# A change to a kernel

A Trainium2 kernel in raw Bass. Each change is traced through the code before it is run; then its result is given, and at the end why.

## The inputs

From the reference program:

~~~python
kernel_name = 'mk_metaformer_d1_conv_nchw384_r4_7182b7'
~~~

The reference program's inputs, by name, type and shape:

~~~text
x: float32 [32, 96, 56, 56]
L0_conv_Wf: float32 [384, 96]
L0_conv_bf: float32 [384]
L0_conv_Wv: float32 [384, 96]
L0_conv_bv: float32 [384]
L0_conv_Wp: float32 [96, 384]
L0_conv_bp: float32 [96]
L0_conv_sim_alpha: float32 [1]
L0_conv_sim_beta: float32 [1]
L0_ffn_W1: float32 [384, 96]
L0_ffn_b1: float32 [384]
L0_ffn_W2: float32 [96, 384]
L0_ffn_b2: float32 [96]
~~~

## The kernel

This version passes the check below. Parts that the changes do not touch are left out, as marked.

~~~python
import numpy as np
import concourse.bass as bass
from concourse import mybir
from contextlib import ExitStack
IMAGES, C, SIDE = 32, 96, 56
PIX = SIDE * SIDE
QS = SIDE // 2
QN = QS * QS
HEADS, HD, CENTERS = 8, 48, 16
D = HEADS * HD
HM = HEADS * CENTERS
ROWS_T = 4
T = QS // ROWS_T
TN = ROWS_T * QS
PW = QS // 4
AREA = PW * PW
HALF = PIX // 2
TA = 4
NA, NB = TA * TN, (T - TA) * TN
GROUPS, GSIZE = 5, IMAGES // 5
GQ = GSIZE * 4
XB = 4
BODY = 2 * XB
BODIES = GQ // BODY
F = 4 * C
FC = F // 128
G1, G2 = F // GROUPS, C // GROUPS
HT = QN // 2
BTILES = 6
EPS_C, EPS_T, EPS_Q, QB = 1e-6, 1e-5, 1e-5, 128.0
QCLIP = float(np.float32(QB - EPS_Q))
NORM_FLOOR = 1e-24
LOADS = 14
POOL_SETS = 7
DVE_SUMS, DVE_SIGNS, DVE_ALL = 4, 20, 24
CONSTS = {}
def shape_constants():
    parts = {"ident": np.eye(128), "ones": np.ones((128, 128))}
    j, m = np.meshgrid(np.arange(HM), np.arange(HM), indexing="ij")
    same = j // CENTERS == m // CENTERS
    parts["first"] = np.where(same & (j < m), 1.0, 0.0) - np.eye(HM)
    p = np.arange(128)
    parts["head_of_row"] = np.stack([p < HD, (p >= HD) & (p < 2 * HD)], 1)
    parts["bias_part"] = np.stack([p == C, p == C + 1], 1)
    parts["last_row"] = np.stack([p == C, p == C], 1)
    at = 0
    for name, a in parts.items():
        CONSTS[name] = (at, a.shape[1])
        at += a.shape[1]
    return np.concatenate([a.astype(np.float32) for a in parts.values()], 1)
SHAPE_CONSTANTS = shape_constants()
def build(nc, x, Wf, bf, Wv, bv, Wp, bp, alpha, beta, W1, b1, W2, b2, consts, out):
    f32, f16, bf16 = mybir.dt.float32, mybir.dt.float16, mybir.dt.bfloat16
    ALU, ACT, AX = mybir.AluOpType, mybir.ActivationFunctionType, mybir.AxisListType
    ctx = ExitStack()
    with ctx:
        def sb(name, shape, dt=f32):
            return ctx.enter_context(nc.sbuf_tensor(name, shape, dt))
        def sem(name):
            return ctx.enter_context(nc.semaphore(name))
        ps = ctx.enter_context(nc.psum_tensor("ps", [128, 8, 512], f32))
        xbuf = sb("xbuf", [C, XB, HALF])
        tok = sb("tok", [C + 2, GQ, 2, QN], f16)
        xnT = sb("xnT", [TN, 4, T, C + 1])
        xn = sb("xn", [C + 1, 2, QN])
        cenx = sb("cenx", [C + 1, 4, CENTERS])
        cbd = sb("cbd", [C, 2, 4, 2, CENTERS])
        csq = sb("csq", [C, 2, HM])
        cn2 = sb("cn2", [HM, 2])
        cinv = sb("cinv", [HM, 2])
        qT = sb("qT", [HM, C + 1])
        Q = sb("Q", [C + 1, 2, HM])
        sq = sb("sq", [TN, T, D])
# ... lines 74 to 97 left out
        ident16 = sb("ident16", [128, 128], bf16)
        first16 = sb("first16", [HM, HM], bf16)
        halfpow = sb("halfpow", [128, HM])
        wf = sb("wf", [C, 4, C + 1])
        wfT = sb("wfT", [C + 1, D])
        V = sb("V", [C + 1, 4, 2, C + 1])
        b1h = sb("b1h", [C + 2, F], f16)
# ... lines 105 to 109 left out
        alphac, betac = sb("alphac", [HM, 1]), sb("betac", [TN, 1])
        def const(name, rows=128):
            at, n = CONSTS[name]
            return cst[0:rows, at:at + n]
        def bank(b, rows, n, at=0):
            return ps[0:rows, b, at:at + n]
        def pair(b, rows, n):
            return ps[0:rows, b:b + 2, :].rearrange("p b n -> p (b n)")[:, 0:n]
        ident, ones = const("ident"), const("ones")
# ... lines 119 to 126 left out
        def early(rows, *shape):
            n = int(np.prod(shape))
            a = y32.rearrange("p q n -> p (q n)")[0:rows, room[0]:room[0] + n]
            room[0] += n
            names = "abc"[:len(shape)]
            return a.rearrange(f"p ({' '.join(names)}) -> p {' '.join(names)}", **dict(zip(names, shape)))
        wv, wp = early(C, 4, C + 1), early(C, D)
        wph = early(C, 4, 2, C)
        w1, gt1, w2, gt2 = early(G1, GROUPS, C), early(G1, GROUPS, C), early(G2, GROUPS, F), early(G2, GROUPS, F)
        b1s, b1l = early(C + 2, F), early(C + 2, F)
        NAMES = """x_side x_T x_stats x_sum x_dif x_half x_d2 x_v x_var x_rstd x_shift x_norm0 x_norm xn_ps0 xn_ps xn_copied0 xn_copied cen_x cen_f cen_bd
            cen_sq q_ps cen_n2 cen_inv q_scaled q_T q_done s_ps n2_done n2_floor n_newton0 n_square0 n_part0 n_factor0 n_newton1
            n_square1 n_part1 n_slope1 n_curve1 n_factor1 n_inverse cos_done sig_done top_done eq_done
            eqT_ps eqT_copied first_ps sim_done simT_ps0 simT_ps simT_copied0 simT_copied u_ps u_done a_ps a_rden a_done o_ps0 o_ps t_done
            t_T t_stats t_sum t_dif t_half t_d2 t_v t_var t_rstd t_shift t_norm0 t_norm n_ps0 n_ps n_hi0 n_hi n_lo0 n_lo y_clip final""".split()
        S = {n: sem("s_" + n) for n in NAMES}
# ... lines 143 to 151 left out
        w_loaded, pe_set, dve_set, pool_set = sem("w_loaded"), sem("pe_set"), sem("dve_set"), sem("pool_set")
        BANKS = ((0, TA, 0, NA, "0"), (TA, T, NA, QN, ""))
        def reached(eng, s, n):
            if n > 0:
                eng.wait_ge(s, n)
        def done(eng, name, q):
            reached(eng, S[name], q + 1)
        X, M, A, R = 4, 3, 2, 0
        FFN, FINAL, FILL = "ffn", "final", "fill"
        def pipeline(eng, g, part, steps):
            left_out = {"first": FINAL, "middle": None, "last": FFN}[part]
            steps = [s[:3] for s in steps if (left_out is None or left_out not in s) and (part == "last" or FILL not in s)]
            def slots(js, body, runs):
                for j in js:
                    for phase, lag, step in steps:
                        d = j - lag + phase
                        if runs(j - lag, d):
                            step(d % BODY, g * GQ + body * BODY + d, body * BODY + d, g * BODIES + body + d // BODY)
            if part == "last":
                slots(range(BODY + 1), 0, lambda n, d: n >= 0 and d < BODY)
                return
            slots(range(-X if part == "first" else 0, BODY), 0, lambda n, d: d >= 0 and (n >= 0 or part == "first"))
            for b in range(1, BODIES):
                slots(range(BODY), b, lambda n, d: True)
            slots([BODY], BODIES - 1, lambda n, d: n < BODY)
# ... lines 177 to 188 left out
        def in_tail(place):
            return range(4 * place, 4 * place + 4) if place < GQ // 4 else ()
        def y_tile(k, place):
            return y32[0:C, bass.ds(place, 1), k % 2 * HT:(k % 2 + 1) * HT].rearrange("c a n -> c (a n)")
        def image_rows(k, lo=0, n=QS):
            v = xbuf[:, k // 2, :].rearrange("c (r w) -> c r w", w=SIDE)
            return v[:, lo:lo + n, k % 2 * QS:(k % 2 + 1) * QS]
        def heads(ap):
            return ap.rearrange("p (h m) -> p h m", m=CENTERS)
        def over_centers(ap):
            return ap.unsqueeze(2).broadcast_to([TN, T * HEADS, CENTERS])
        block = ctx.enter_context(nc.Block())
        @block.sync
        def _(sp):
            per_row = [(cst[:, :], consts), (w1[:, :, :], W1[0:G1 * GROUPS, :].rearrange("(g r) c -> r g c", g=GROUPS)),
                       (w2[:, :, :], W2[0:G2 * GROUPS, :].rearrange("(g r) f -> r g f", g=GROUPS)),
                       (wf[:, :, 0:C], Wf.rearrange("(k r) c -> r k c", k=4)),
                       (wv[:, :, 0:C], Wv.rearrange("(k r) c -> r k c", k=4)),
                       (wf[:, :, C:C + 1], bf.rearrange("(k r a) -> r k a", k=4, a=1)),
                       (wv[:, :, C:C + 1], bv.rearrange("(k r a) -> r k a", k=4, a=1)),
                       (wp[:, :], Wp),
                       (b1s[C:C + 1, :], b1.rearrange("(a f) -> a f", a=1)),
# ... lines 211 to 220 left out
            def half(a, image, j):
                return a[bass.ds(image + j // 2, 1), j % 2, :, :].rearrange("a c n -> c (a n)")
            def load(src, image, j):
                sp.dma_start(xbuf[:, j, :], half(src, image, j)).then_inc(x_in[j], 16)
            def store(image, j):
                sp.dma_start(half(o_half, image, j), xbuf[:, j, :]).then_inc(t_out[j], 16)
            def load_t(image, j):
                sp.dma_start(fin[:, j % 2, :], half(o_half, image, j)).then_inc(f_in[j % 2], 16)
# ... lines 229 to 251 left out
            def group(g, part):
                for b in range(BODIES - 1):
                    body(g, b, part, False)
                body(g, BODIES - 1, part, True)
# ... lines 256 to 276 left out
        def _(pool):
            nc.gpsimd.memset(halfpow[:, :], -0.5).then_inc(pool_set, 1)
            nc.gpsimd.memset(xnT[:, :, :, C:C + 1], 1.0).then_inc(pool_set, 1)
            nc.gpsimd.memset(nT[:, :, :, C:C + 2], 1.0).then_inc(pool_set, 1)
            nc.gpsimd.memset(w1T[:, :], 0.0).then_inc(pool_set, 1)
            nc.gpsimd.memset(w2T[:, :, :], 0.0).then_inc(pool_set, 1)
            nc.gpsimd.memset(gam[:, :, :], 0.0).then_inc(pool_set, 1)
            nc.gpsimd.memset(uT[:, :, :, :], 0.0).then_inc(pool_set, 1)
            pool.wait_ge(pool_set, POOL_SETS)
            def means(a, at):
                return a[:, :, at:at + 2].rearrange("p t j -> p j t")
            def moments(s, eps):
                def step(k, q, place, use):
                    b = k % 2
                    a, w = st[s][:, b, :, :], mo[s][:, b, :, :]
                    done(pool, s + "_stats", q)
                    done(pool, s + "_norm", q - 2)
                    nc.gpsimd.tensor_tensor(w[:, 0:4:2, :], means(a, 1), means(a, 4), ALU.add).then_inc(S[s + "_sum"], 1)
                    nc.gpsimd.tensor_tensor(w[:, 1, :], a[:, :, 1], a[:, :, 4], ALU.subtract).then_inc(S[s + "_dif"], 1)
                    done(pool, s + "_sum", q)
                    nc.gpsimd.tensor_scalar(w[:, 6, :], w[:, 2, :], 1.0 / C, eps, ALU.mult, ALU.add).then_inc(S[s + "_v"], 1)
                    done(pool, s + "_dif", q)
                    nc.gpsimd.tensor_scalar(w[:, 3:5, :], w[:, 0:2, :], -0.5, 0.0, ALU.mult, ALU.add)\
                        .then_inc(S[s + "_half"], 1)
                    done(pool, s + "_half", q)
                    nc.gpsimd.tensor_tensor(w[:, 5, :], w[:, 4, :], w[:, 4, :], ALU.mult).then_inc(S[s + "_d2"], 1)
                    done(pool, s + "_v", q)
                    done(pool, s + "_d2", q)
                    nc.gpsimd.tensor_tensor(w[:, 7, :], w[:, 5, :], w[:, 6, :], ALU.add).then_inc(S[s + "_var"], 1)
                    done(pool, s + "_var", q)
                    nc.gpsimd.tensor_tensor(w[:, 8, :], w[:, 7, :], halfpow[0:TN, 0:T], ALU.pow).then_inc(S[s + "_rstd"], 1)
                    done(pool, s + "_rstd", q)
                    nc.gpsimd.tensor_tensor(w[:, 9, :], w[:, 3, :], w[:, 8, :], ALU.mult).then_inc(S[s + "_shift"], 1)
                return step
            def center_squares(k, q, place, use):
                b = k % 2
                done(pool, "cen_bd", q)
                done(pool, "q_ps", q - 2)
                v = cbd[:, b, :, :, :].rearrange("c k h m -> c (k h m)")
                nc.gpsimd.tensor_tensor(csq[:, b, :], v, v, ALU.mult).then_inc(S["cen_sq"], 1)
            def norm_guess(k, q, place, use):
                done(pool, "n2_done", q)
                nc.gpsimd.tensor_scalar(n2c[:, :], n2[:, :], NORM_FLOOR, 0.0, ALU.max, ALU.add).then_inc(S["n2_floor"], 1)
                done(pool, "n2_floor", q)
                done(pool, "cos_done", q - 1)
                i32 = mybir.dt.int32
                nc.gpsimd.tensor_scalar(ninv[:, :].bitcast(i32), n2c[:, :].bitcast(i32), -0.5, float(0x5F3759DF),
                                        ALU.mult, ALU.add).then_inc(S["n_newton0"], 1)
            def newton(k, q, place, use):
                done(pool, "n_newton0", q)
                nc.gpsimd.tensor_tensor(ny2[:, :], ninv[:, :], ninv[:, :], ALU.mult).then_inc(S["n_square0"], 1)
                done(pool, "n_square0", q)
                nc.gpsimd.tensor_tensor(nxy[:, :], ny2[:, :], n2c[:, :], ALU.mult).then_inc(S["n_part0"], 1)
                done(pool, "n_part0", q)
                nc.gpsimd.tensor_scalar(nxy[:, :], nxy[:, :], -0.5, 1.5, ALU.mult, ALU.add).then_inc(S["n_factor0"], 1)
                done(pool, "n_factor0", q)
                nc.gpsimd.tensor_tensor(ninv[:, :], ninv[:, :], nxy[:, :], ALU.mult).then_inc(S["n_newton1"], 1)
            def cubic(k, q, place, use):
# ... lines 335 to 338 left out
                done(pool, "n_part1", q)
                nc.gpsimd.tensor_scalar(ny2[:, :], nxy[:, :], 0.375, -1.25, ALU.mult, ALU.add).then_inc(S["n_slope1"], 1)
                done(pool, "n_slope1", q)
                nc.gpsimd.tensor_tensor(nxy[:, :], ny2[:, :], nxy[:, :], ALU.mult).then_inc(S["n_curve1"], 1)
                done(pool, "n_curve1", q)
                nc.gpsimd.tensor_scalar(nxy[:, :], nxy[:, :], 1.0, 1.875, ALU.mult, ALU.add).then_inc(S["n_factor1"], 1)
                done(pool, "n_factor1", q)
                nc.gpsimd.tensor_tensor(ninv[:, :], ninv[:, :], nxy[:, :], ALU.mult).then_inc(S["n_inverse"], 1)
            def center_norms(k, q, place, use):
                b = k % 2
                done(pool, "cen_n2", q)
                done(pool, "q_done", q - 2)
                nc.gpsimd.tensor_tensor(cinv[:, b:b + 1], cn2[:, b:b + 1], halfpow[0:HM, 0:1], ALU.pow).then_inc(S["cen_inv"], 1)
            def marks(k, q, place, use):
                done(pool, "top_done", q)
                done(pool, "eqT_ps", q - 1)
                nc.gpsimd.tensor_tensor(heads(eq[:, :]), heads(sig[:, k % 2, :]), over_centers(top[:, :]), ALU.subtract)\
                    .then_inc(S["eq_done"], 1)
            def clipped(g, part):
                def step(k, q, place, use):
                    if isinstance(place, int) and place == 0:
                        pool.wait_ge(g_bound, 2 * g)
                    for d in in_tail(place) if part == "last" else (place,):
                        y = y32[0:C, bass.ds(d, 1), :].rearrange("c a n -> c (a n)")
                        nc.gpsimd.tensor_scalar(y, y, bound[0:C, 0:1], bound[0:C, 1:2], ALU.min, ALU.max)\
                            .then_inc(S["y_clip"], 1)
                return step
            def attention(g, part):
                return [(X, 1, moments("x", EPS_C)), (M, 1, norm_guess), (M, 1, newton), (M, 1, cubic),
                         (X, 1, center_squares), (R, 0, clipped(g, part), FINAL), (X, 1, center_norms),
                        (A, 0, marks), (R, 0, moments("t", EPS_T), FFN)]
            def group(g, part):
                pipeline(pool, g, part, attention(g, part))
                def middle_chunk(k, i, place):
                    reached(pool, b_gelu, i + 1)
                    reached(pool, by_ps, i - 2)
                    nc.gpsimd.tensor_copy(ghi[:, k % 3, HT:2 * HT], gel[:, k % 3, HT:2 * HT]).then_inc(b_mid, 1)
                second_pass(pool, g, [(0, middle_chunk)])
# ... lines 377 to 381 left out
        def _(act):
            def normalise(s, b0, part):
                t0, t1, _, _, end = BANKS[part]
                def step(k, q, place, use):
                    if part == 0:
                        done(act, s + "_shift", q)
                        if s == "x":
                            done(act, "u_ps", q - 4)
                        else:
                            done(act, "n_ps", q - 2)
                    m = mo[s][:, k % 2, :, :]
                    for t in range(t0, t1):
                        dst = xnT[:, k % 4, t, 0:C] if s == "x" else nT[:, k % 2, t, 0:C]
                        ins = nc.scalar.activation(dst, bank(b0 + part, TN, C, (t - t0) * C), ACT.Identity,
                                                   bias=m[:, 9, t:t + 1], scale=m[:, 8, t:t + 1])
                    ins.then_inc(S[s + "_norm" + end], 1)
                return step
# ... lines 399 to 404 left out
            def copy_x(part):
                _, _, lo, hi, end = BANKS[part]
                def step(k, q, place, use):
                    done(act, "xn_ps" + end, q)
                    if part == 0:
                        done(act, "s_ps", q - 2)
                    nc.scalar.copy(xn[:, k % 2, lo:hi], bank(part, C + 1, hi - lo))\
                        .then_inc(S["xn_copied" + end], 1)
                return step
            def squares(t0, t1):
                def step(k, q, place, use):
                    if t0 == 0:
                        done(act, "n2_done", q - 1)
                    for t in range(t0, t1):
                        reached(act, f_ps, q * T + t + 1)
                        nc.scalar.activation(sq[:, t, :], bank(2 + t % 2, TN, D), ACT.Square).then_inc(f_sq, 1)
                return step
            def sigmoid(k, q, place, use):
                done(act, "cos_done", q)
                done(act, "sim_done", q - 2)
                nc.scalar.activation(sig[:, k % 2, :], cosb[:, :], ACT.Sigmoid, bias=betac[:, :]).then_inc(S["sig_done"], 1)
# ... lines 426 to 430 left out
            def copy_sim(part):
                _, _, lo, hi, end = BANKS[part]
                def step(k, q, place, use):
                    done(act, "simT_ps" + end, q)
                    if part == 0:
                        done(act, "o_ps", q - 1)
                    nc.scalar.copy(simT[:, lo:hi], bank(4 + part, HM, hi - lo)).then_inc(S["simT_copied" + end], 1)
                return step
            def n_high(half, part):
                _, _, lo, hi, end = BANKS[half]
                def step(k, q, place, use):
                    done(act, "n_ps" + end, q)
                    if part != "first" and half == 0:
                        done(act, "final", q - GQ)
                    o = tok[:, bass.ds(place, 1), 0, lo:hi].rearrange("p a n -> p (a n)")
                    nc.scalar.copy(o, bank(6 + half, C + 2, hi - lo)).then_inc(S["n_hi" + end], 1)
                return step
            def attention(part):
                return [(R, 1, normalise("t", 6, 1), FFN), (A, 1, copy_sim(0)), (R, 1, n_high(0, part), FFN),
                        (A, 1, copy_sim(1)), (R, 1, n_high(1, part), FFN), (X, 1, normalise("x", 0, 0)),
                        (X, 1, normalise("x", 0, 1)), (X, 1, copy_x(0)), (X, 1, copy_x(1)),
                        (A, 0, sigmoid), (M, 0, squares(0, 2)), (X, 0, gather), (M, 0, squares(2, 5)),
                        (A, 0, copy_eq), (M, 0, squares(5, 7)), (R, 0, normalise("t", 6, 0), FFN)]
            act.wait_ge(w_loaded, 16 * LOADS)
            def group(g, part):
                pipeline(act, g, part, attention(part))
                if part != "first":
                    for i in range(2):
                        act.wait_ge(f_out[i], g * (16 * GSIZE))
                def gelu(k, i, place):
                    reached(act, bh_ps, i + 1)
# ... lines 462 to 482 left out
        def _(dve):
            count = [0]
            def step(ins):
                count[0] += 1
                ins.then_inc(dve_set, 1)
                dve.wait_ge(dve_set, count[0])
# ... lines 489 to 507 left out
                step(v.tensor_scalar(wph[:, :, h, :], wpT, const("head_of_row", C)[:, h:h + 1], None, ALU.mult))
# ... lines 509 to 517 left out
            for i in range(2):
                step(v.tensor_copy(V[:, 2 * i:2 * i + 2, :, 0:C],
                                   bank(4 + i, C + 1, 4 * C).rearrange("c (k h o) -> c k h o", k=2, h=2)))
            step(v.tensor_copy(w1T[0:C, 0:G1 * GROUPS], bank(6, C, G1 * GROUPS)))
            step(v.tensor_copy(w2T[:, :, 0:G2 * GROUPS],
                               bank(7, 128, FC * C).rearrange("f (c o) -> f c o", c=FC)[:, :, 0:G2 * GROUPS]))
            assert count[0] == DVE_ALL
# ... lines 525 to 527 left out
            def stats(s, b0, g=0):
                def step(k, q, place, use):
                    if s == "t" and place == 0 and g > 0:
                        second_scale(g)
                    done(dve, s + "_T", q)
                    done(dve, s + "_rstd", q - 2)
                    for t in range(T):
                        src = bank(b0, TN, C, t * C) if t < TA else bank(b0 + 1, TN, C, (t - TA) * C)
                        last_one = v.bn_stats(st[s][:, k % 2, t, :], src)
                    last_one.then_inc(S[s + "_stats"], 1)
                return step
            def pooled(k, q, place, use):
                done(dve, "xn_copied", q)
                done(dve, "u_done", q - 4)
                blocks = xn[:, k % 2, :].rearrange("c (a r b w) -> c a b r w", a=4, r=PW, b=4)
                v.tensor_reduce(cenx[:, k % 4, :].rearrange("c (a b) -> c a b", a=4), blocks, AX.XY, ALU.add)\
                    .then_inc(S["cen_x"], 1)
            def centers(k, q, place, use):
                done(dve, "cen_f", q)
                done(dve, "q_ps", q - 2)
                f = bank(0, C, 4 * CENTERS).rearrange("r (k m) -> r k m", k=4)
                mask = const("head_of_row", C)
                v.tensor_tensor(cbd[:, k % 2, :, :, :], f.unsqueeze(2).broadcast_to([C, 4, 2, CENTERS]),
                                mask.unsqueeze(1).unsqueeze(3).broadcast_to([C, 4, 2, CENTERS]), ALU.mult)\
                    .then_inc(S["cen_bd"], 1)
            def center_floor(k, q, place, use):
                done(dve, "q_ps", q)
                done(dve, "cen_inv", q - 2)
                v.tensor_scalar(cn2[:, k % 2:k % 2 + 1], bank(0, HM, 1, 64), NORM_FLOOR * AREA * AREA, None, ALU.max)\
                    .then_inc(S["cen_n2"], 1)
            def q_scaled(k, q, place, use):
                done(dve, "cen_inv", q)
                v.tensor_scalar(qT[:, :], bank(0, HM, C + 1, 128), cinv[:, k % 2:k % 2 + 1], alphac[:, :],
                                ALU.mult, ALU.mult).then_inc(S["q_scaled"], 1)
            def q_placed(k, q, place, use):
                done(dve, "q_T", q)
                done(dve, "s_ps", q - 2)
                v.tensor_copy(Q[:, k % 2, :], bank(0, C + 1, HM, 256)).then_inc(S["q_done"], 1)
            def norms(t0, t1):
                def step(k, q, place, use):
                    reached(dve, f_sq, q * T + t1)
                    if t0 == 0:
                        done(dve, "n2_floor", q - 1)
                    ins = v.reduce_sum(n2[:, t0 * HEADS:t1 * HEADS],
                                       sq[:, t0:t1, :].rearrange("p t (h d) -> p (t h) d", d=HD), AX.X)
                    if t1 == T:
                        ins.then_inc(S["n2_done"], 1)
                return step
            def cosine(k, q, place, use):
# ... lines 577 to 581 left out
            def maxima(k, q, place, use):
                done(dve, "sig_done", q)
                v.tensor_reduce(top[:, :], heads(sig[:, k % 2, :]), AX.X, ALU.max).then_inc(S["top_done"], 1)
            def masked(k, q, place, use):
                done(dve, "first_ps", q)
# ... lines 587 to 589 left out
            def summed(k, q, place, use):
                done(dve, "u_ps", q)
                done(dve, "a_ps", q - 1)
                sums = cenx[:, k % 4, :].unsqueeze(1).broadcast_to([C + 1, HEADS, CENTERS])
                v.scalar_tensor_tensor(uT[:, :, 0, :], sums, 1.0 / AREA, heads(bank(4, C + 1, HM)), ALU.mult, ALU.add)\
                    .then_inc(S["u_done"], 1)
            def denominators(k, q, place, use):
                done(dve, "a_ps", q)
                v.reciprocal(rden[:, :], bank(5, HM, 1, C)).then_inc(S["a_rden"], 1)
            def shares(k, q, place, use):
                done(dve, "a_rden", q)
                done(dve, "o_ps", q - 1)
                v.tensor_scalar(aggp[:, :], bank(5, HM, C), rden[:, :], None, ALU.mult).then_inc(S["a_done"], 1)
            def residual(half):
                _, _, lo, hi, end = BANKS[half]
                def step(k, q, place, use):
                    done(dve, "o_ps" + end, q)
                    o = bank(4 + half, C, hi - lo).rearrange("c (r w) -> c r w", w=QS)
                    t = image_rows(k, lo // QS, (hi - lo) // QS)
                    ins = v.scalar_tensor_tensor(t, o, bpc[:, :], t, ALU.add, ALU.add)
                    if half == 1:
                        ins.then_inc(S["t_done"], 1)
                return step
            def n_low(half):
                _, _, lo, hi, end = BANKS[half]
                def step(k, q, place, use):
                    done(dve, "n_hi" + end, q)
                    high, low = (tok[:, bass.ds(place, 1), i, lo:hi].rearrange("p a n -> p (a n)") for i in range(2))
                    v.tensor_tensor(low, bank(6 + half, C + 2, hi - lo), high, ALU.subtract).then_inc(S["n_lo" + end], 1)
                return step
            def h_largest(u0, u1):
                def step(k, q, place, use):
                    for u in range(u0, u1):
                        reached(dve, h_ps, q * (2 * FC) + u + 1)
                        o = hmax[:, bass.ds(place * (2 * FC) + u, 1)]
                        v.tensor_reduce(o, bank(6 + u % 2, 128, HT), AX.X, ALU.max, apply_absolute_value=True)\
                            .then_inc(h_max, 1)
                    if u1 == 2 * FC and place == GQ - 1:
                        reached(dve, h_max, (q + 1) * (2 * FC))
                        largest(hmax[:, :], 0, 128)
                return step
# ... lines 631 to 647 left out
            def finish(part):
                def one(k, q, place, use):
                    if k % 2 == 0:
                        dve.wait_ge(f_in[k // 2 % 2], use * 32 + (k // 4 + 1 - 2 * BODIES) * 16)
                    done(dve, "y_clip", q - GQ)
                    t = fin[:, k // 2 % 2, k % 2 * QN:(k % 2 + 1) * QN]
                    v.scalar_tensor_tensor(t, y_of(place), scale[0:C, 1:2], t, ALU.mult, ALU.add).then_inc(S["final"], 1)
                def step(k, q, place, use):
                    for d in in_tail(place):
                        one(d % BODY, GROUPS * GQ + d, d, GROUPS * BODIES + d // BODY)
                return step if part == "last" else one
            def attention(g, part):
                return [(M, 1, norms(TA, T)), (R, 1, n_low(0), FFN), (R, 1, n_low(1), FFN), (A, 1, summed),
                         (R, 1, h_largest(0, 2), FFN), (A, 1, denominators), (A, 1, shares),
                         (R, 1, h_largest(2, 3), FFN), (R, 1, h_largest(3, 4), FFN),
                         (X, 1, pooled), (R, 1, h_largest(4, 5), FFN), (M, 1, cosine), (X, 1, centers), (A, 1, residual(0)),
                         (R, 1, h_largest(5, 6), FFN), (A, 1, residual(1)), (X, 1, center_floor),
                         (A, 0, maxima), (X, 1, q_scaled), (R, 0, stats("t", 6, g), FFN),
                         (X, 1, q_placed), (M, 0, norms(0, TA)),
                         (X, 0, stats("x", 0)), (A, 0, masked), (R, 0, finish(part), FINAL)]
# ... lines 668 to 694 left out
        def _(pe):
            mm, tr = nc.tensor.matmul, nc.tensor.transpose
            pe.wait_ge(w_loaded, 16 * LOADS)
            pe.wait_ge(dve_set, DVE_SUMS)
            mm(bank(0, G1, GROUPS), ones[0:G1, 0:G1], wsum1[:, :], start=True, stop=True)
            mm(bank(1, G2, GROUPS), ones[0:G2, 0:G2], wsum2[:, :], start=True, stop=True)
            for k in range(4):
                tr(bank(2, C + 1, C, k * C), wf[:, k, :], ident[0:C, 0:C])
                ins = tr(bank(3, C, C, k * C), wp[:, k * C:(k + 1) * C], ident[0:C, 0:C])
            ins.then_inc(pe_set, 1)
            pe.wait_ge(dve_set, DVE_SIGNS)
            for k in range(4):
                mm(bank(4 + k // 2, C + 1, 2 * C, k % 2 * 2 * C), wv[:, k, :],
                   wph[:, k, :, :].rearrange("r h o -> r (h o)"), start=True, stop=True)
            for g in range(GROUPS):
                tr(bank(6, C, G1, g * G1), w1[:, g, :], ident[0:G1, 0:G1])
                for c in range(FC):
                    ins = tr(bank(7, 128, G2, c * C + g * G2), w2[:, g, c * 128:(c + 1) * 128], ident[0:G2, 0:G2])
            ins.then_inc(pe_set, 1)
            pe.wait_ge(dve_set, DVE_ALL)
            def tile_bank(b0, rows, n, t):
                return bank(b0, rows, n, t * n) if t < TA else bank(b0 + 1, rows, n, (t - TA) * n)
            def to_tokens(s, b0, g=0):
                def step(k, q, place, use):
                    if s == "x":
                        done(pe, "x_side", q)
                        done(pe, "q_done", q - 1)
                    else:
                        done(pe, "t_done", q + 1 - k % 2)
                        reached(pe, h_max, q * (2 * FC))
                        if place == 0 and g > 0:
                            second_largest(g)
                            pe.wait_ge(g_eps, 2 * g)
                    for t in range(T):
                        if s == "x":
                            src = xq[:, k % 2, t * TN:(t + 1) * TN]
                        else:
                            src = xbuf[:, k // 2, k % 2 * QN + t * TN:k % 2 * QN + (t + 1) * TN]
                        ins = tr(tile_bank(b0, TN, C, t), src, ident[0:C, 0:C])
                    ins.then_inc(S[s + "_T"], 1)
                return step
            def x_back(part):
                t0, t1, _, _, end = BANKS[part]
                def step(k, q, place, use):
                    done(pe, "x_norm" + end, q)
                    for t in range(t0, t1):
                        ins = tr(bank(part, C + 1, TN, (t - t0) * TN), xnT[:, k % 4, t, :], ident[0:TN, 0:TN])
                    ins.then_inc(S["xn_ps" + end], 1)
                return step
            def centers(k, q, place, use):
                done(pe, "cen_x", q)
                done(pe, "xn_copied", q)
                for c in range(4):
                    ins = mm(bank(0, C, CENTERS, c * CENTERS), wfT[:, c * C:(c + 1) * C], cenx[:, k % 4, :],
                             start=True, stop=True)
                ins.then_inc(S["cen_f"], 1)
            def center_products(k, q, place, use):
                done(pe, "cen_bd", q)
                done(pe, "cen_sq", q)
                mm(bank(0, HM, 1, 64), csq[:, k % 2, :], ones[0:C, 0:1], start=True, stop=True)
                n = 2 * CENTERS
                for c in range(4):
                    ins = mm(ps[c * n:(c + 1) * n, 0, 128:128 + C + 1],
                             cbd[:, k % 2, c, :, :].rearrange("r h m -> r (h m)"), wf[:, c, :], start=True, stop=True)
                ins.then_inc(S["q_ps"], 1)
            def unread(n):
                for _ in range(n):
                    mm(bank(6, 128, 256), ident, cst[:, 0:256], start=True, stop=True)
            def fill(n):
                def step(k, q, place, use):
                    unread(n)
                return step
            def end_of_group(g):
                def step(k, q, place, use):
                    if q == g * GQ + GQ - 1 + X:
                        reached(pe, h_max, (g + 1) * (GQ * 2 * FC) - 1)
                        unread(4)
                return step
            def q_back(k, q, place, use):
                done(pe, "q_scaled", q)
                tr(bank(0, C + 1, HM, 256), qT[:, :], ident).then_inc(S["q_T"], 1)
            def features(t0, t1):
                def step(k, q, place, use):
                    if t0 == 0:
                        done(pe, "cos_done", q - 1)
                    for t in range(t0, t1):
                        if t in (0, TA):
                            done(pe, "xn_copied0" if t == 0 else "xn_copied", q)
                        if t >= 2:
                            reached(pe, f_sq, q * T + t - 1)
                        mm(bank(2 + t % 2, TN, D), xn[:, k % 2, t * TN:(t + 1) * TN], wfT[:, :], start=True, stop=True)\
                            .then_inc(f_ps, 1)
                return step
# ... lines 788 to 808 left out
                def step(k, q, place, use):
                    done(pe, "sim_done", q)
                    for t in range(t0, t1):
                        ins = tr(tile_bank(4, HM, TN, t), sim[:, k % 2, t * HM:(t + 1) * HM], ident[0:TN, 0:TN])
                    ins.then_inc(S["simT_ps" + end], 1)
# ... lines 814 to 829 left out
            def spread(part):
                _, _, lo, hi, end = BANKS[part]
                def step(k, q, place, use):
                    done(pe, "a_done", q)
                    mm(bank(4 + part, C, hi - lo), aggp[:, :], simT[:, lo:hi], start=True, stop=True)\
                        .then_inc(S["o_ps" + end], 1)
                return step
            def t_back(part):
                t0, t1, _, _, end = BANKS[part]
                def step(k, q, place, use):
                    done(pe, "t_norm" + end, q)
                    for t in range(t0, t1):
                        ins = tr(tile_bank(6, C + 2, TN, t), nT[:, k % 2, t, :], ident[0:TN, 0:TN])
                    ins.then_inc(S["n_ps" + end], 1)
# ... lines 844 to 850 left out
            def hidden_tiles(u0, u1):
                def step(k, q, place, use):
                    for u in range(u0, u1):
                        if u < 2:
                            done(pe, "n_lo0" if u == 0 else "n_lo", q)
                        if u >= 2:
                            reached(pe, h_max, q * (2 * FC) + u - 1)
                        hidden(bank(6 + u % 2, 128, HT), place, u // FC, u % FC).then_inc(h_ps, 1)
                return step
            def attention(g):
                return [(M, 1, scores), (A, 1, sim_back(0)), (R, 1, t_back(0), FFN), (A, 1, sim_back(1)),
                        (R, 1, t_back(1), FFN), (A, 1, aggregate), (R, 1, hidden_tiles(0, 2), FFN), (A, 1, fill(2), FILL), (A, 1, project),
                        (X, 1, fill(2), FILL),
                        (X, 1, x_back(0)), (R, 1, hidden_tiles(2, 4), FFN), (X, 1, x_back(1)),
                        (R, 1, hidden_tiles(4, 5), FFN), (A, 1, spread(0)), (R, 1, hidden_tiles(5, 6), FFN),
                        (X, 1, centers), (A, 1, spread(1)), (M, 0, features(0, 1)), (X, 1, center_products), (X, 1, end_of_group(g), FFN),
                        (M, 0, features(1, 2)), (R, 0, to_tokens("t", 6, g), FFN), (M, 0, features(2, 4)),
                        (X, 1, q_back), (M, 0, features(4, 6)), (A, 0, marks_back), (X, 0, to_tokens("x", 0)),
                        (M, 0, features(6, 7)), (A, 0, find_first)]
            def column_to_row(n, i):
                pe.wait_ge(g_max, n)
                tr(bank(7, 1, 128), gam[:, i, 0:1], ident).then_inc(g_T, 1)
            def row_to_column(n, i):
                pe.wait_ge(g_row, n)
# ... lines 875 to 908 left out
INPUTS = ["x"] + ["L0_conv_" + n for n in ("Wf", "bf", "Wv", "bv", "Wp", "bp", "sim_alpha", "sim_beta")] \
    + ["L0_ffn_" + n for n in ("W1", "b1", "W2", "b2")]
def kernel(**inputs):
# ... lines 912 to 916 left out
    args = [nc.dram_tensor(n, a.shape, mybir.dt.from_np(a.dtype), kind="ExternalInput").ap() for n, a in arrays.items()]
    args.append(nc.dram_tensor("out_0", (IMAGES, C, SIDE, SIDE), mybir.dt.float32, kind="ExternalOutput").ap())
# ... lines 919 to 922 left out
~~~

## The check

Each version is built for the chip and then run in the instruction-level simulator with its race detector on. The run must end, and the outputs must be finite and agree with the reference within bounds. A version can fail by a data race, a semaphore race, a deadlock, NaN or inf, wrong values, a read of memory that it has not written, or a refusal by the build. The simulator fills memory that was never written with NaN and refuses most reads of bytes that still belong to an earlier tile.

## Change 1, to the kernel above

~~~diff
--- before.py
+++ after.py
@@ -31,8 +31,8 @@
 QCLIP = float(np.float32(QB - EPS_Q))
 NORM_FLOOR = 1e-24
 LOADS = 14
-POOL_SETS = 7
-DVE_SUMS, DVE_SIGNS, DVE_ALL = 4, 20, 24
+POOL_SETS = 8
+DVE_SUMS, DVE_SIGNS, DVE_ALL = 4, 20, 26
 CONSTS = {}
 def shape_constants():
     parts = {"ident": np.eye(128), "ones": np.ones((128, 128))}
@@ -63,10 +63,12 @@
         tok = sb("tok", [C + 2, GQ, 2, QN], f16)
         xnT = sb("xnT", [TN, 4, T, C + 1])
         xn = sb("xn", [C + 1, 2, QN])
-        cenx = sb("cenx", [C + 1, 4, CENTERS])
-        cbd = sb("cbd", [C, 2, 4, 2, CENTERS])
-        csq = sb("csq", [C, 2, HM])
+        cenx = sb("cenx", [C + 1, 4, 3, CENTERS])
+        cenr = sb("cenr", [C + 1, HM])
+        qU = sb("qU", [HM, C + 1])
+        cprod = sb("cprod", [HM, C + 1])
         cn2 = sb("cn2", [HM, 2])
+        cfl = sb("cfl", [HM, 2])
         cinv = sb("cinv", [HM, 2])
         qT = sb("qT", [HM, C + 1])
         Q = sb("Q", [C + 1, 2, HM])
@@ -98,7 +100,8 @@
         ident16 = sb("ident16", [128, 128], bf16)
         first16 = sb("first16", [HM, HM], bf16)
         halfpow = sb("halfpow", [128, HM])
-        wf = sb("wf", [C, 4, C + 1])
+        wf = sb("wf", [HD, HEADS, C + 1])
+        G = sb("G", [C + 1, HEADS, C + 1])
         wfT = sb("wfT", [C + 1, D])
         V = sb("V", [C + 1, 4, 2, C + 1])
         b1h = sb("b1h", [C + 2, F], f16)
@@ -134,8 +137,8 @@
         wph = early(C, 4, 2, C)
         w1, gt1, w2, gt2 = early(G1, GROUPS, C), early(G1, GROUPS, C), early(G2, GROUPS, F), early(G2, GROUPS, F)
         b1s, b1l = early(C + 2, F), early(C + 2, F)
-        NAMES = """x_side x_T x_stats x_sum x_dif x_half x_d2 x_v x_var x_rstd x_shift x_norm0 x_norm xn_ps0 xn_ps xn_copied0 xn_copied cen_x cen_f cen_bd
-            cen_sq q_ps cen_n2 cen_inv q_scaled q_T q_done s_ps n2_done n2_floor n_newton0 n_square0 n_part0 n_factor0 n_newton1
+        NAMES = """x_side x_T x_stats x_sum x_dif x_half x_d2 x_v x_var x_rstd x_shift x_norm0 x_norm xn_ps0 xn_ps xn_copied0 xn_copied cen_x cen_r cen_T q_side
+            q_ps cen_n2 cen_floor cen_inv q_scaled q_T q_done s_ps n2_done n2_floor n_newton0 n_square0 n_part0 n_factor0 n_newton1
             n_square1 n_part1 n_slope1 n_curve1 n_factor1 n_inverse cos_done sig_done top_done eq_done
             eqT_ps eqT_copied first_ps sim_done simT_ps0 simT_ps simT_copied0 simT_copied u_ps u_done a_ps a_rden a_done o_ps0 o_ps t_done
             t_T t_stats t_sum t_dif t_half t_d2 t_v t_var t_rstd t_shift t_norm0 t_norm n_ps0 n_ps n_hi0 n_hi n_lo0 n_lo y_clip final""".split()
@@ -202,9 +205,9 @@
         def _(sp):
             per_row = [(cst[:, :], consts), (w1[:, :, :], W1[0:G1 * GROUPS, :].rearrange("(g r) c -> r g c", g=GROUPS)),
                        (w2[:, :, :], W2[0:G2 * GROUPS, :].rearrange("(g r) f -> r g f", g=GROUPS)),
-                       (wf[:, :, 0:C], Wf.rearrange("(k r) c -> r k c", k=4)),
+                       (wf[:, :, 0:C], Wf.rearrange("(k r) c -> r k c", k=HEADS)),
                        (wv[:, :, 0:C], Wv.rearrange("(k r) c -> r k c", k=4)),
-                       (wf[:, :, C:C + 1], bf.rearrange("(k r a) -> r k a", k=4, a=1)),
+                       (wf[:, :, C:C + 1], bf.rearrange("(k r a) -> r k a", k=HEADS, a=1)),
                        (wv[:, :, C:C + 1], bv.rearrange("(k r a) -> r k a", k=4, a=1)),
                        (wp[:, :], Wp),
                        (b1s[C:C + 1, :], b1.rearrange("(a f) -> a f", a=1)),
@@ -282,6 +285,7 @@
             nc.gpsimd.memset(w2T[:, :, :], 0.0).then_inc(pool_set, 1)
             nc.gpsimd.memset(gam[:, :, :], 0.0).then_inc(pool_set, 1)
             nc.gpsimd.memset(uT[:, :, :, :], 0.0).then_inc(pool_set, 1)
+            nc.gpsimd.memset(cenx[:, :, :, :], 0.0).then_inc(pool_set, 1)
             pool.wait_ge(pool_set, POOL_SETS)
             def means(a, at):
                 return a[:, :, at:at + 2].rearrange("p t j -> p j t")
@@ -308,12 +312,6 @@
                     done(pool, s + "_rstd", q)
                     nc.gpsimd.tensor_tensor(w[:, 9, :], w[:, 3, :], w[:, 8, :], ALU.mult).then_inc(S[s + "_shift"], 1)
                 return step
-            def center_squares(k, q, place, use):
-                b = k % 2
-                done(pool, "cen_bd", q)
-                done(pool, "q_ps", q - 2)
-                v = cbd[:, b, :, :, :].rearrange("c k h m -> c (k h m)")
-                nc.gpsimd.tensor_tensor(csq[:, b, :], v, v, ALU.mult).then_inc(S["cen_sq"], 1)
             def norm_guess(k, q, place, use):
                 done(pool, "n2_done", q)
                 nc.gpsimd.tensor_scalar(n2c[:, :], n2[:, :], NORM_FLOOR, 0.0, ALU.max, ALU.add).then_inc(S["n2_floor"], 1)
@@ -344,11 +342,19 @@
                 nc.gpsimd.tensor_scalar(nxy[:, :], nxy[:, :], 1.0, 1.875, ALU.mult, ALU.add).then_inc(S["n_factor1"], 1)
                 done(pool, "n_factor1", q)
                 nc.gpsimd.tensor_tensor(ninv[:, :], ninv[:, :], nxy[:, :], ALU.mult).then_inc(S["n_inverse"], 1)
+            def spread_centers(k, q, place, use):
+                done(pool, "cen_x", q)
+                done(pool, "cen_T", q - 1)
+                nc.gpsimd.tensor_copy(heads(cenr[:, :]), cenx[:, k % 4, 1, :].unsqueeze(1).broadcast_to([C + 1, HEADS, CENTERS]))\
+                    .then_inc(S["cen_r"], 1)
             def center_norms(k, q, place, use):
                 b = k % 2
                 done(pool, "cen_n2", q)
+                nc.gpsimd.tensor_scalar(cfl[:, b:b + 1], cn2[:, b:b + 1], NORM_FLOOR * AREA * AREA, 0.0, ALU.max, ALU.add)\
+                    .then_inc(S["cen_floor"], 1)
+                done(pool, "cen_floor", q)
                 done(pool, "q_done", q - 2)
-                nc.gpsimd.tensor_tensor(cinv[:, b:b + 1], cn2[:, b:b + 1], halfpow[0:HM, 0:1], ALU.pow).then_inc(S["cen_inv"], 1)
+                nc.gpsimd.tensor_tensor(cinv[:, b:b + 1], cfl[:, b:b + 1], halfpow[0:HM, 0:1], ALU.pow).then_inc(S["cen_inv"], 1)
             def marks(k, q, place, use):
                 done(pool, "top_done", q)
                 done(pool, "eqT_ps", q - 1)
@@ -365,7 +371,7 @@
                 return step
             def attention(g, part):
                 return [(X, 1, moments("x", EPS_C)), (M, 1, norm_guess), (M, 1, newton), (M, 1, cubic),
-                         (X, 1, center_squares), (R, 0, clipped(g, part), FINAL), (X, 1, center_norms),
+                         (X, 1, spread_centers), (R, 0, clipped(g, part), FINAL), (X, 1, center_norms),
                         (A, 0, marks), (R, 0, moments("t", EPS_T), FFN)]
             def group(g, part):
                 pipeline(pool, g, part, attention(g, part))
@@ -419,6 +425,10 @@
                         reached(act, f_ps, q * T + t + 1)
                         nc.scalar.activation(sq[:, t, :], bank(2 + t % 2, TN, D), ACT.Square).then_inc(f_sq, 1)
                 return step
+            def copy_products(k, q, place, use):
+                done(act, "q_ps", q)
+                done(act, "q_scaled", q - 1)
+                nc.scalar.copy(qU[:, :], bank(0, HM, C + 1, 128)).then_inc(S["q_side"], 1)
             def sigmoid(k, q, place, use):
                 done(act, "cos_done", q)
                 done(act, "sim_done", q - 2)
@@ -448,7 +458,7 @@
             def attention(part):
                 return [(R, 1, normalise("t", 6, 1), FFN), (A, 1, copy_sim(0)), (R, 1, n_high(0, part), FFN),
                         (A, 1, copy_sim(1)), (R, 1, n_high(1, part), FFN), (X, 1, normalise("x", 0, 0)),
-                        (X, 1, normalise("x", 0, 1)), (X, 1, copy_x(0)), (X, 1, copy_x(1)),
+                        (X, 1, normalise("x", 0, 1)), (X, 1, copy_x(0)), (X, 1, copy_x(1)), (X, 1, copy_products),
                         (A, 0, sigmoid), (M, 0, squares(0, 2)), (X, 0, gather), (M, 0, squares(2, 5)),
                         (A, 0, copy_eq), (M, 0, squares(5, 7)), (R, 0, normalise("t", 6, 0), FFN)]
             act.wait_ge(w_loaded, 16 * LOADS)
@@ -518,6 +528,9 @@
             for i in range(2):
                 step(v.tensor_copy(V[:, 2 * i:2 * i + 2, :, 0:C],
                                    bank(4 + i, C + 1, 4 * C).rearrange("c (k h o) -> c k h o", k=2, h=2)))
+            for i in range(2):
+                step(v.tensor_copy(G[:, 4 * i:4 * i + 4, :],
+                                   bank(i, C + 1, 4 * (C + 1)).rearrange("c (h o) -> c h o", h=4)))
             step(v.tensor_copy(w1T[0:C, 0:G1 * GROUPS], bank(6, C, G1 * GROUPS)))
             step(v.tensor_copy(w2T[:, :, 0:G2 * GROUPS],
                                bank(7, 128, FC * C).rearrange("f (c o) -> f c o", c=FC)[:, :, 0:G2 * GROUPS]))
@@ -540,29 +553,24 @@
                 done(dve, "xn_copied", q)
                 done(dve, "u_done", q - 4)
                 blocks = xn[:, k % 2, :].rearrange("c (a r b w) -> c a b r w", a=4, r=PW, b=4)
-                v.tensor_reduce(cenx[:, k % 4, :].rearrange("c (a b) -> c a b", a=4), blocks, AX.XY, ALU.add)\
+                v.tensor_reduce(cenx[:, k % 4, 1, :].rearrange("c (a b) -> c a b", a=4), blocks, AX.XY, ALU.add)\
                     .then_inc(S["cen_x"], 1)
-            def centers(k, q, place, use):
-                done(dve, "cen_f", q)
-                done(dve, "q_ps", q - 2)
-                f = bank(0, C, 4 * CENTERS).rearrange("r (k m) -> r k m", k=4)
-                mask = const("head_of_row", C)
-                v.tensor_tensor(cbd[:, k % 2, :, :, :], f.unsqueeze(2).broadcast_to([C, 4, 2, CENTERS]),
-                                mask.unsqueeze(1).unsqueeze(3).broadcast_to([C, 4, 2, CENTERS]), ALU.mult)\
-                    .then_inc(S["cen_bd"], 1)
-            def center_floor(k, q, place, use):
-                done(dve, "q_ps", q)
-                done(dve, "cen_inv", q - 2)
-                v.tensor_scalar(cn2[:, k % 2:k % 2 + 1], bank(0, HM, 1, 64), NORM_FLOOR * AREA * AREA, None, ALU.max)\
-                    .then_inc(S["cen_n2"], 1)
+            def center_norms(k, q, place, use):
+                done(dve, "cen_T", q)
+                done(dve, "q_side", q)
+                done(dve, "cen_floor", q - 2)
+                b = k % 2
+                v.tensor_tensor_reduce(cprod[:, :], bank(0, HM, C + 1, 256), qU[:, :], 1.0, 0.0, ALU.mult, ALU.add,
+                                       accum_out=cn2[:, b:b + 1]).then_inc(S["cen_n2"], 1)
             def q_scaled(k, q, place, use):
                 done(dve, "cen_inv", q)
-                v.tensor_scalar(qT[:, :], bank(0, HM, C + 1, 128), cinv[:, k % 2:k % 2 + 1], alphac[:, :],
+                done(dve, "q_T", q - 1)
+                v.tensor_scalar(qT[:, :], qU[:, :], cinv[:, k % 2:k % 2 + 1], alphac[:, :],
                                 ALU.mult, ALU.mult).then_inc(S["q_scaled"], 1)
             def q_placed(k, q, place, use):
                 done(dve, "q_T", q)
                 done(dve, "s_ps", q - 2)
-                v.tensor_copy(Q[:, k % 2, :], bank(0, C + 1, HM, 256)).then_inc(S["q_done"], 1)
+                v.tensor_copy(Q[:, k % 2, :], bank(0, C + 1, HM, 384)).then_inc(S["q_done"], 1)
             def norms(t0, t1):
                 def step(k, q, place, use):
                     reached(dve, f_sq, q * T + t1)
@@ -590,7 +598,7 @@
             def summed(k, q, place, use):
                 done(dve, "u_ps", q)
                 done(dve, "a_ps", q - 1)
-                sums = cenx[:, k % 4, :].unsqueeze(1).broadcast_to([C + 1, HEADS, CENTERS])
+                sums = cenx[:, k % 4, 1, :].unsqueeze(1).broadcast_to([C + 1, HEADS, CENTERS])
                 v.scalar_tensor_tensor(uT[:, :, 0, :], sums, 1.0 / AREA, heads(bank(4, C + 1, HM)), ALU.mult, ALU.add)\
                     .then_inc(S["u_done"], 1)
             def denominators(k, q, place, use):
@@ -660,8 +668,8 @@
                 return [(M, 1, norms(TA, T)), (R, 1, n_low(0), FFN), (R, 1, n_low(1), FFN), (A, 1, summed),
                          (R, 1, h_largest(0, 2), FFN), (A, 1, denominators), (A, 1, shares),
                          (R, 1, h_largest(2, 3), FFN), (R, 1, h_largest(3, 4), FFN),
-                         (X, 1, pooled), (R, 1, h_largest(4, 5), FFN), (M, 1, cosine), (X, 1, centers), (A, 1, residual(0)),
-                         (R, 1, h_largest(5, 6), FFN), (A, 1, residual(1)), (X, 1, center_floor),
+                         (X, 1, pooled), (R, 1, h_largest(4, 5), FFN), (M, 1, cosine), (X, 1, center_norms), (A, 1, residual(0)),
+                         (R, 1, h_largest(5, 6), FFN), (A, 1, residual(1)),
                          (A, 0, maxima), (X, 1, q_scaled), (R, 0, stats("t", 6, g), FFN),
                          (X, 1, q_placed), (M, 0, norms(0, TA)),
                          (X, 0, stats("x", 0)), (A, 0, masked), (R, 0, finish(part), FINAL)]
@@ -698,14 +706,17 @@
             pe.wait_ge(dve_set, DVE_SUMS)
             mm(bank(0, G1, GROUPS), ones[0:G1, 0:G1], wsum1[:, :], start=True, stop=True)
             mm(bank(1, G2, GROUPS), ones[0:G2, 0:G2], wsum2[:, :], start=True, stop=True)
+            for h in range(HEADS):
+                tr(bank(2, C + 1, HD, h * HD), wf[:, h, :], ident[0:HD, 0:HD])
             for k in range(4):
-                tr(bank(2, C + 1, C, k * C), wf[:, k, :], ident[0:C, 0:C])
                 ins = tr(bank(3, C, C, k * C), wp[:, k * C:(k + 1) * C], ident[0:C, 0:C])
             ins.then_inc(pe_set, 1)
             pe.wait_ge(dve_set, DVE_SIGNS)
             for k in range(4):
                 mm(bank(4 + k // 2, C + 1, 2 * C, k % 2 * 2 * C), wv[:, k, :],
                    wph[:, k, :, :].rearrange("r h o -> r (h o)"), start=True, stop=True)
+            for h in range(HEADS):
+                mm(bank(h // 4, C + 1, C + 1, h % 4 * (C + 1)), wf[:, h, :], wf[:, h, :], start=True, stop=True)
             for g in range(GROUPS):
                 tr(bank(6, C, G1, g * G1), w1[:, g, :], ident[0:G1, 0:G1])
                 for c in range(FC):
@@ -741,21 +752,18 @@
                         ins = tr(bank(part, C + 1, TN, (t - t0) * TN), xnT[:, k % 4, t, :], ident[0:TN, 0:TN])
                     ins.then_inc(S["xn_ps" + end], 1)
                 return step
-            def centers(k, q, place, use):
+            def centers_turned(k, q, place, use):
+                done(pe, "cen_r", q)
+                done(pe, "q_side", q)
+                tr(bank(0, HM, C + 1, 256), cenr[:, :], ident[0:C + 1, 0:C + 1]).then_inc(S["cen_T"], 1)
+            def center_products(k, q, place, use):
                 done(pe, "cen_x", q)
                 done(pe, "xn_copied", q)
-                for c in range(4):
-                    ins = mm(bank(0, C, CENTERS, c * CENTERS), wfT[:, c * C:(c + 1) * C], cenx[:, k % 4, :],
-                             start=True, stop=True)
-                ins.then_inc(S["cen_f"], 1)
-            def center_products(k, q, place, use):
-                done(pe, "cen_bd", q)
-                done(pe, "cen_sq", q)
-                mm(bank(0, HM, 1, 64), csq[:, k % 2, :], ones[0:C, 0:1], start=True, stop=True)
-                n = 2 * CENTERS
-                for c in range(4):
-                    ins = mm(ps[c * n:(c + 1) * n, 0, 128:128 + C + 1],
-                             cbd[:, k % 2, c, :, :].rearrange("r h m -> r (h m)"), wf[:, c, :], start=True, stop=True)
+                n, turned = 2 * CENTERS, cenx[:, k % 4, :, :].rearrange("c s m -> c (s m)")
+                for h in range(2):
+                    for c in range(4):
+                        ins = mm(ps[c * n:(c + 1) * n, 0, 128:128 + C + 1], turned[:, (1 - h) * CENTERS:(1 - h) * CENTERS + n],
+                                 G[:, 2 * c + h, :], start=h == 0, stop=h == 1)
                 ins.then_inc(S["q_ps"], 1)
             def unread(n):
                 for _ in range(n):
@@ -772,7 +780,7 @@
                 return step
             def q_back(k, q, place, use):
                 done(pe, "q_scaled", q)
-                tr(bank(0, C + 1, HM, 256), qT[:, :], ident).then_inc(S["q_T"], 1)
+                tr(bank(0, C + 1, HM, 384), qT[:, :], ident).then_inc(S["q_T"], 1)
             def features(t0, t1):
                 def step(k, q, place, use):
                     if t0 == 0:
@@ -863,7 +871,7 @@
                         (X, 1, fill(2), FILL),
                         (X, 1, x_back(0)), (R, 1, hidden_tiles(2, 4), FFN), (X, 1, x_back(1)),
                         (R, 1, hidden_tiles(4, 5), FFN), (A, 1, spread(0)), (R, 1, hidden_tiles(5, 6), FFN),
-                        (X, 1, centers), (A, 1, spread(1)), (M, 0, features(0, 1)), (X, 1, center_products), (X, 1, end_of_group(g), FFN),
+                        (X, 1, center_products), (A, 1, spread(1)), (M, 0, features(0, 1)), (X, 1, centers_turned), (X, 1, end_of_group(g), FFN),
                         (M, 0, features(1, 2)), (R, 0, to_tokens("t", 6, g), FFN), (M, 0, features(2, 4)),
                         (X, 1, q_back), (M, 0, features(4, 6)), (A, 0, marks_back), (X, 0, to_tokens("x", 0)),
                         (M, 0, features(6, 7)), (A, 0, find_first)]
~~~

### Trace

1. Hunks in order.
- `POOL_SETS` 7→8, `DVE_ALL` 24→26.
- `cenx` becomes [97,4,3,16]; new `cenr` [97,128], `qU`, `cprod` [128,97], `cfl` [128,2]; `cbd`, `csq` go.
- `wf` becomes [48,8,97]; new `G` [97,8,97].
- Semaphores: `cen_f`, `cen_bd`, `cen_sq` out; `cen_r`, `cen_T`, `q_side`, `cen_floor` in.
- `wf`, `bf` loads use `k=HEADS`.
- Pool: memset of `cenx`; `center_squares` replaced by `spread_centers`; the floor moves into `center_norms`.
- ACT: `copy_products`, bank 0 columns 128:225 → `qU`.
- DVE: two copies into `G` from banks 0, 1; `pooled` and `summed` use `cenx[:, k % 4, 1, :]`; new `center_norms` reads bank 0 columns 256:353; `q_scaled` reads `qU`; `q_placed` reads columns 384:512.
- PE: eight `wf` transposes to bank 2; eight Gram matmuls to banks 0, 1; `centers_turned`; `center_products` in two passes; `q_back` to column 384; step order.

2. Counts. Eight memsets give `pool_set` 8. Two more `step` calls after `DVE_SIGNS` give 24+2 = 26, as the assert demands. The number of loads is unchanged, so `LOADS` holds. Semaphores grow by one name.

3. Does `wfT` keep its layout? Transpose h writes bank 2 columns 48h:48h+48, rows 0:97, for feature rows 48h..48h+47. Columns 0:384 are in feature order, as the four 96-wide transposes left them. `pe_set` rides on the last `wp` transpose, which follows them on PE. The copy to `wfT` is left out.

4. Gram setup. `mm(bank(h // 4, C + 1, C + 1, h % 4 * (C + 1)), wf[:, h, :], wf[:, h, :])`: K=48, output [97,97], last columns 291:388, inside 512. Each is a complete group; `start=True` clears bits and leaves data. Banks 0, 1 held the `wsum` products. Are these consumed first? PE waits `dve_set` ≥ 20, every DVE `step` waits on its own completion, and steps 21–24 of the kernel before the change read banks 4–7, so no counted reader of the `wsum` products in banks 0, 1 remains. The `G` copies follow the `V` copies, whose wait on `pe_set` is left out; the printed increment sits on the last `w2` transpose, after the Gram matmuls, and the Trainium skill page "TensorE: Matmul & The Clock Gate" states that matmuls complete in program order. PE reads `G` only after `dve_set` ≥ 26.

5. Who writes `cenx` sections 0 and 2? Only the pool memset. Is it ordered before DVE's first write of section 1 and PE's first read? Pool waits `pool_set` ≥ 8, then increments `x_shift` for q=0; ACT waits on it and increments `x_norm0`, `x_norm`; PE waits, increments `xn_ps`; ACT `xn_copied`; `pooled` and `center_products` both wait `xn_copied`. The chain closes it.

6. Values of `center_products`. `turned` is [0 | cen | 0], 48 columns. h=0 takes columns 16:48 = [cen, 0] against `G[:, 2c]`; h=1 takes 0:32 = [0, cen] against `G[:, 2c+1]`. Output partitions 32c..32c+15 get cen^T G_2c, the next 16 get cen^T G_2c+1: row 16·head+m, the old layout. The old value was (W cen)^T W per head, equal to cen^T G, G symmetric. The norm sum of cen·(G cen) equals |W_h cen|², in fp32; the floor `max` is kept, now on pool.

7. Do the interleaved groups clear each other? Order: h=0 c=0..3 with start, then h=1 c=0..3. The Trainium skill page "PSUM — Partial Sum Buffer" states that a first matmul clears bits over the bank only on the quadrants it writes. Each c writes one quadrant (32c:32c+32), so c=1 leaves c=0's bits set. No other matmul comes between the eight, so h=1 accumulates.

8. Bank 0 per item q, in order: `x_back(0)`; ACT `copy_x(0)`; PE products wait `xn_copied` q (ACT issues `copy_x(1)` after `copy_x(0)`, and `pooled` sits between); ACT `copy_products` waits `q_ps`; PE `centers_turned` waits `q_side` q, so it does not write while ACT reads; DVE `center_norms` waits `cen_T` and `q_side`; pool waits `cen_n2`, `cen_floor`; `q_scaled` waits `cen_inv`; `q_back` waits `q_scaled`; `q_placed` waits `q_T`; `to_tokens("x")` for q+1 waits `q_done` q. Each access follows the completion of the last one. The columns 128:225, 256:353, 384:512 are disjoint and the last ends at the bank edge. All rows read were written: 128 for products and `cen_T`, 97 for `q_T`.

9. Reuse of the single buffers, q = 0, a middle 11, and the last.
- `cenr`: write q waits `cen_T` ≥ q (none for q=0, 11 for q=11), the read by PE of q-1.
- `qU`: write q waits `q_scaled` q-1, which follows `center_norms` q-1 through `cen_inv`.
- `cn2` slot b: waits `cen_floor` q-2. `cfl` slot b: pool waits `cen_n2` q, later than `q_scaled` q-1, later than `cen_inv` q-2.
- `cinv`: `q_done` q-2 retained. `qT`: `q_T` q-1 added.
- `cprod`: rewritten each item, never read; ordered through `cen_T` q, which descends from `q_done` q-1.
- `cenx` slot k%4: readers PE and pool of q-4 precede `q_done` q-4, which precedes `xn_copied` q.
The removed waits (`q_ps` q-2, `cen_inv` q-2) guarded `cbd`, `csq` and the old reader of `cn2`, all gone.

10. Deadlock? Every new step is (X,1), so d = j+3 on all engines, once per item. One slot by hand:
- ACT `copy_products` now precedes `sigmoid` and `squares(0, 2)`. It needs `q_ps`; PE's products need `cen_x` (DVE `pooled`, needing `xn_copied`, earlier on ACT). PE steps before products need nothing from ACT after `copy_products`.
- DVE `center_norms` precedes `residual(0)` and needs `cen_T`. PE reaches `centers_turned` via `spread(1)` (`a_done`, from `shares`, earlier on DVE) and `features(0, 1)` (`cos_done` d-1: d = j+3, so j+2, the `cosine` of this slot, just before `center_norms`). `hidden_tiles(5, 6)` needs `h_max` count through u=3, from `h_largest(3, 4)`, earlier.
- `cen_r`: pool passes `norm_guess`, `newton`, `cubic` (need `norms(TA, T)`, first on DVE), then needs `cen_x`.
- Pool `center_norms` follows `clipped`, whose `g_bound` wait stood in the same position before.
- `h_largest(5, 6)` and `residual` wait on PE steps already passed. No cycle.

11. Legality. Pool touches SBUF only; ACT reads PSUM in fp32. `tensor_tensor_reduce` has one PSUM input, one SBUF input, both from partition 0, shapes [128,97], fp32 accumulator. The Trainium skill does not say what its positional arguments mean; as written they read as scale 1.0, seed 0.0, multiply, add. `cen_n2` is attached to that call. The transpose of `cenr` [97,128] uses a 97×97 identity and gives [128,97].

12. Space per partition. Added: `G` 3104, `wf` +1552, `cenx` +512, `cenr` 512, `qU` 388, `cprod` 388, `cfl` 8 = 6464 bytes. Removed: `cbd` 1024, `csq` 1024. Net +4416 bytes. The total cannot be formed, lines 74 to 97 being left out.

13. Weighing. No printed line yields a fault: the bank 0 chain is fully ordered, the groups are per quadrant, the counts match. The riskiest new access is `centers_turned` writing bank 0 while ACT copies the products, closed by `done(pe, "q_side", q)`; next is the zero padding of `cenx`, closed by the chain of step 5. Remaining doubt lies with SBUF room, which would show as a build refusal, and the form of the new DVE call. The forecast is a pass.

Verdict before the run: it passes the check (chance of passing: 70 in 100).

### Result

The version passed the check. It also gave the right result on a Trainium2 chip.

## Why change 1 passed

A near version failed with a data race:

~~~text
PsumBankConflict: PSUM bank conflict (core 0): Activation READ(ps) and the earlier PE WRITE(ps) both use PSUM bank 0, partitions 0-31, and nothing orders them: the earlier instruction is PE instruction #70 and engine Activation is only synchronized with PE instructions through #68.
Prior Instruction I-31529 :  PE Matmult wait:S[s_cen_r]>=1 out=[dt.float32@ps_set+256:[[4096, 128], [1, 97]]] in=[dt.float32@cst_set:[[390, 97], [1, 97]], dt.float32@cenr_set:[[128, 97], [1, 128]]] start_tensor_calc=True stop_tensor_calc=True is_transpose=True tile_size=(128, 128) tile_position=(0, 0)  update:S[s_cen_T]++1
[cut]
~~~

From that version to this one:

~~~diff
--- before.py
+++ after.py
@@ -755,4 +755,5 @@
             def centers_turned(k, q, place, use):
                 done(pe, "cen_r", q)
+                done(pe, "q_side", q)
                 tr(bank(0, HM, C + 1, 256), cenr[:, :], ident[0:C + 1, 0:C + 1]).then_inc(S["cen_T"], 1)
             def center_products(k, q, place, use):
~~~

The change moves more traffic through PSUM bank 0. `copy_products` on ScalarE reads columns 128:225, and `centers_turned` on TensorE writes columns 256:353, both on all 128 partitions. The columns are disjoint, but the Trainium skill page "PSUM — Partial Sum Buffer" states that two engines in one bank and quadrant collide whatever the addresses, with an error and wrong read data. That rule decides the case.

`cen_r` does not order the pair. It descends from `cen_x` through pool's `spread_centers` and never passes through the ScalarE copy. The line `done(pe, "q_side", q)` holds the transpose until the copy has completed.

The near version lacks that line. Its message names the prior instruction: the transpose that waits on `s_cen_r`, reads `cenr`, writes `ps` at offset 256 and increments `s_cen_T`. The Activation read is not named, but the count identifies it. The message has Activation synchronized through PE #68 and the transpose at #70. The setup issues 46 PE instructions, and for q = 0 `to_tokens` adds 7, `x_back` 7 and `center_products` 8, so #68 is the matmul that increments `q_ps`, #69 is `features(0, 1)` and #70 is the transpose. The read is `copy_products`, whose only wait at q = 0 is `q_ps`.

The old `center_products` wrote bank 0 after `cen_bd`, which VectorE raised once its own read of the bank was done. The rest of the chain (`cen_T`, `cen_n2`, `cen_inv`, `q_scaled`, `q_T`, `q_done`) keeps one engine in the bank at a time.

The trace in hindsight. Step 8 decided it: it followed bank 0 access by access and closed the transpose against the ScalarE copy with the `q_side` wait, which step 13 named as the riskiest access. The counts hold: 8 memsets, 24+2 = 26, 6464 − 2048 = 4416 bytes.

Steps 3 and 4 rested on left-out lines (the `wfT` copy, the `pe_set` wait, the readers of the `wsum` products), step 10 on `cosine`, `cubic` and the code that raises `g_bound`, and step 11 on a guess at the arguments of `tensor_tensor_reduce`. The pass and the chip result settle SBUF room, the form of that call and the values.

To carry over. When a change adds a TensorE write or a ScalarE or VectorE read to a PSUM bank already in use, list every access to that bank and quadrant in order and find the wait between each pair of engines. Disjoint columns do not replace that wait, and a wait for the write's input data does not order it against a reader of the bank unless the chain behind that wait passes through that read.
